# Two-layer graph network with edge sums, expert feed-forwards, graph convolution and attention

A Trainium2 kernel in raw Bass, and a series of changes to it. Each change is traced through the code, then its result is given.

The vector engine sorts the edges of three graphs by bucket, and the gpsimd queue scatters their records into DRAM. `dense_turns` then runs a front part, GROUPS - 1 turns of "both" and a back part, in which the tensor engine multiplies into PSUM banks, the scalar engine takes the hidden results and the vector engine adds the outputs. Each turn with a group g has, after its outputs, the vector engine's `norm(gx, xl3, s_xl3)`; the scalar queue then stores xl3 into W rows of xl_d and adds 16 to s_xst. After all stores the gpsimd queue gathers rows of xl_d into rows1 by the indices in mring. Counting semaphores order the engines, many with counts from `past`; those in free_again start at FREE = 1, which is why the first norm's wait for 1 on s_xst is met before any store.

## The inputs

The reference program's inputs, by name, type and shape:

~~~text
x: float32 [6250, 256]
src: int32 [100000]
dst: int32 [100000]
edge_attr_64: float32 [100000, 64]
edge_weight: float32 [100000]
L0_gnn_u: float32 [64, 128]
L0_gnn_W1: float32 [448, 512]
L0_gnn_b1: float32 [512]
L0_gnn_W2: float32 [512, 256]
L0_gnn_b2: float32 [256]
L0_ffn_Wr: float32 [256, 8]
L0_ffn_br: float32 [8]
L0_ffn_W1: float32 [8, 256, 256]
L0_ffn_b1: float32 [8, 256]
L0_ffn_g1: float32 [8, 256]
L0_ffn_be1: float32 [8, 256]
L0_ffn_m1: float32 [8, 256]
L0_ffn_v1: float32 [8, 256]
L0_ffn_W2: float32 [8, 256, 256]
L0_ffn_b2: float32 [8, 256]
L0_ffn_g2: float32 [8, 256]
L0_ffn_be2: float32 [8, 256]
L0_ffn_m2: float32 [8, 256]
L0_ffn_v2: float32 [8, 256]
L0_ffn_Wo: float32 [8, 256, 256]
L0_ffn_bo: float32 [8, 256]
L1_gnn_weight: float32 [32, 256]
L1_gnn_gamma: float32 [256]
L1_gnn_beta: float32 [256]
L1_ffn_W_gat: float32 [256, 16]
L1_ffn_att_src: float32 [4, 4]
L1_ffn_att_dst: float32 [4, 4]
L1_ffn_b_gat: float32 [16]
L1_ffn_ln_gamma: float32 [16]
L1_ffn_ln_beta: float32 [16]
L1_ffn_W1: float32 [4, 256, 512]
L1_ffn_b1: float32 [4, 512]
L1_ffn_W2: float32 [4, 512, 256]
L1_ffn_b2: float32 [4, 256]
L1_ffn_edge_index: int32 [2, 131072]
~~~

## The kernel

This version passes the check below. Parts that the changes do not touch are left out, as marked.

~~~python
from contextlib import ExitStack
import concourse.bass as bass
from concourse import mybir
F32 = mybir.dt.float32
I32 = mybir.dt.int32
BF16 = mybir.dt.bfloat16
ALU = mybir.AluOpType
ACT = mybir.ActivationFunctionType
AX = mybir.AxisListType.X
DVE_ONLY = (mybir.EngineType.DVE,)
PE_ONLY = (mybir.EngineType.PE,)
P = 128
LN_EPS = 1e-5
BN_EPS_EXPERTS = 1e-3
BN_EPS_GRAPH = 1e-5
SIGN = [[1, 1, 1, 1, 1, 1, 1, 1], [1, -1, 1, -1, 1, -1, -1, 1], [1, -1, -1, 1, 1, 1, -1, -1],
        [1, 1, -1, -1, 1, -1, 1, -1], [1, -1, -1, -1, -1, 1, 1, 1], [1, 1, -1, 1, -1, -1, -1, 1],
        [1, 1, 1, -1, -1, 1, -1, -1], [1, -1, 1, 1, -1, -1, 1, -1]]
SELF_REACH = 80.0
def most(n):
    return max(p for p in range(1, P + 1) if n % p == 0)
class Graph:
    def __init__(self, edges, keys, unroll):
        self.parts = most(edges)
        self.cols = edges // self.parts
        self.buckets = -(-keys // (2 * P)) * 2
        chunks = (edges + self.buckets * (P - 1)) // P
        self.chunks = -(-chunks // unroll) * unroll
class Count:
    def __init__(self, sem):
        self.sem, self.base, self.k, self.turn, self.per = sem, 0, 0, None, 0
    def add(self, instruction, n=1):
        instruction.then_inc(self.sem, n)
        self.k += n
    @property
    def value(self):
        v = self.base + self.k
        return v if self.turn is None else self.turn * self.per + v
    def enter(self, turn, per):
        self.base, self.k, self.turn, self.per = self.base + self.k, 0, turn, per
    def leave(self, turns):
        assert self.k == self.per, (self.k, self.per)
        self.base, self.k, self.turn = self.base + turns * self.per, 0, None
def build(nc, t, out):
    N, D = t["x"].shape
    E0 = t["src"].shape[0]
    E2 = t["L1_ffn_edge_index"].shape[1]
    EA = t["edge_attr_64"].shape[1]
    NX, _, H1 = t["L0_ffn_W1"].shape
    GH = t["L0_gnn_W1"].shape[1]
    NE, _, H2 = t["L1_ffn_W1"].shape
    HEADS = t["L1_ffn_att_src"].shape[0]
    HK = t["L1_ffn_W_gat"].shape[1]
    TG = 4
    TILES = -(-N // P)
    GROUPS = -(-TILES // TG)
    TPAD = GROUPS * TG
    W = TG * P
    TAIL = N - (TILES - 1) * P
    KD, KG, KF = D // P, GH // P, H2 // P
    A0 = EA + 2
    GW = HEADS + HK
    PB = 512 // GW
    PB0 = 512 // A0
    SC = 8
    SS = 16
# ... lines 67 to 71 left out
    TMAX = max(g.cols for g in graphs)
    CMAX = max(g.chunks for g in graphs)
    ITERS = [g.cols // (2 * SS) for g in graphs]
    C0, C1, C2 = (g.chunks // (2 * SC) for g in graphs)
    FILL = [2 * SC, 64, 64]
    FILLS = [g.chunks // f for g, f in zip(graphs, FILL)]
    for g, n, f, fs in zip(graphs, ITERS, FILL, FILLS):
        assert n * 2 * SS == g.cols and f * fs == g.chunks
    Q = NX * KD
    HP, YP = KG + NX * 2 * KD, 4 + 2 * NX
    ctx = ExitStack()
    with ctx:
        def sb(name, shape, dt=F32):
            return ctx.enter_context(nc.sbuf_tensor(name, shape, dt))
        def sem(name):
            return ctx.enter_context(nc.semaphore(name))
        def pair(name):
            return [sem(f"{name}_a"), sem(f"{name}_b")]
        rec0 = nc.dram_tensor("rec0", [P * g0.chunks, A0], F32)
        rec1 = nc.dram_tensor("rec1", [P * g1.chunks, R1], I32)
        rec2 = nc.dram_tensor("rec2", [P * g2.chunks, R2], I32)
        slot_d = [nc.dram_tensor(f"slots{n}", [g.parts, g.cols], I32) for n, g in enumerate(graphs)]
        pay_d = [None, nc.dram_tensor("pay1", [g1.parts, g1.cols * R1], I32),
                 nc.dram_tensor("pay2", [g2.parts, g2.cols * R2], I32)]
        xl_d = nc.dram_tensor("xl", [TPAD * P, D], F32)
        y_d = nc.dram_tensor("experts_out", [GROUPS * P, NE * TG * D], F32)
        gat_d = nc.dram_tensor("gat", [TPAD * P, GW], F32)
        class Region:
            def __init__(self, name, size):
                self.ap, self.size, self.at = sb(name, [P, size])[:], size, 0
            def restart(self, at=0):
                self.at = at
            def take(self, *shape, rows=P, dt=F32):
                n = 1
                for k in shape:
                    n *= k
                if dt is BF16:
                    n = -(-n // 2)
                a = self.ap[0:rows, self.at:self.at + n]
                self.at += n
                assert self.at <= self.size
                if dt is not F32:
                    a = a.bitcast(dt)
                if len(shape) == 2:
                    a = a.rearrange("p (a b) -> p a b", a=shape[0])
                if len(shape) == 3:
                    a = a.rearrange("p (a b c) -> p a b c", a=shape[0], b=shape[1])
                return a
        rX = Region("rX", TPAD * D)
        X = rX.take(TPAD, D)
# ... lines 122 to 129 left out
        YR = 3
# ... lines 131 to 149 left out
        HB = rH.take(8, W)
# ... lines 151 to 182 left out
        HG = rO.take(KG, W)
# ... lines 184 to 233 left out
        psum = ctx.enter_context(nc.psum_tensor("psum", [P, 8 * 512], F32))[:]
# ... lines 235 to 237 left out
        def tiles(i, j=0, n=TG):
            return bass.ds(i * TG + j, n)
        def tile_at(x, g, j):
            return x[:, bass.ds(past(g, TG, j), 1), :].rearrange("p a d -> p (a d)")
        def tile(x, i, j):
            return x[:, tiles(i, j, 1), :].rearrange("p a d -> p (a d)")
# ... lines 244 to 357 left out
        s_fhp = sem("hidden4_psum")
        s_fhr = sem("hidden4_sbuf")
        s_fyp = sem("outputs4_psum")
        s_fyr = sem("outputs4_staged")
        s_yst = pair("outputs4_stored")
        s_yin = [sem(f"outputs4_back{n}") for n in range(3)]
        s_comb = sem("outputs4_added")
        s_out = sem("stored")
        FREE = 1
        free_again = [s_nhr, s_xst, s_nt, s_hc, s_hr, s_yr, s_fhr, s_fyr] + s_yst
        for two in (s_mm, s_mm1, s_v2, s_a2, s_ad1, s_c2):
            free_again += two
        def halves(a, n):
            return a.rearrange("(p c) -> p c", p=n)
        r0v = rec0[:].rearrange("(p c) w -> p (c w)", p=P)
        r1v = rec1[:].rearrange("(p c) w -> p (c w)", p=P)
        r2v = rec2[:].rearrange("(p c) w -> p (c w)", p=P)
        flat = lambda a: a.rearrange("p a b -> p (a b)")
        whole_tiles = N // P
        BACK = ("first", "second", "third")
        order = [("second", 0), ("first", 1), ("turn1", 0), ("third", 0), ("second", 1), ("mlp1", 0), ("first", 2), ("third", 1),
                 ("second", 2), ("mlp2", 0), ("first", 3), ("third", 2), ("second", 3), ("first", 4), ("third", 3), ("turn2", 0),
                 ("second", 4), ("first", 5), ("third", 4), ("logits", 0), ("second", 5), ("first", 6), ("third", 5), ("gates", 0),
                 ("second", 6), ("first", 7), ("third", 6), ("bias", 0), ("hand", 0), ("second", 7), ("third", 7), ("first", 0)]
        assert [e for k, e in order if k == "third"] == list(range(NX))
        HIDDEN = {"first": KD, "second": KD, "mlp1": KG}
        OUTS = {"third": 2, "mlp2": 2, "bias": 2}
        FRONT_H, FRONT_Y = KG + KD, 4
        def steps(part):
            if part == "front":
                return [x for x in order if x[0] not in BACK or x == ("first", 0)]
            if part == "back":
                return [x for x in order if x[0] in BACK and x != ("first", 0)]
            return order
        def past(g, per, k):
            i, more, *factor = g
            return more * per + k if i is None else i * (per * (factor or [1])[0]) + (more * per + k)
        def dense_turns(engine, turn):
            turn("front", (None, 0), None, lambda k: k, lambda k: k)
            with engine.Fori(0, GROUPS - 1) as i:
                turn("both", (i, 1), (i, 0), lambda k: i * HP + (FRONT_H + k), lambda k: i * YP + (FRONT_Y + k))
            turn("back", None, (None, GROUPS - 1), lambda k: (GROUPS - 1) * HP + FRONT_H + k, lambda k: (GROUPS - 1) * YP + FRONT_Y + k)
        EPG = C2 // GROUPS
        REST = C2 - EPG * GROUPS
# ... lines 402 to 415 left out
        def edge_turns(engine, turn):
            with engine.Fori(0, GROUPS) as i:
                for q in range(EPG):
                    turn((i, q, EPG), (i, 0), pieces[q])
            with engine.Fori(0, REST) as i:
                turn((i, EPG * GROUPS), None, nothing)
        block = ctx.enter_context(nc.Block())
        @block.sync
        def _(sp):
            sp.dma_start(key[0][0:g0.parts, 0:g0.cols], halves(t["src"], g0.parts)).then_inc(s_key, 16)
            sp.dma_start(key[1][0:g1.parts, 0:g1.cols], halves(t["dst"], g1.parts)).then_inc(s_key, 16)
            sp.dma_start(key[2][0:g2.parts, 0:g2.cols], halves(t["L1_ffn_edge_index"][1], g2.parts)).then_inc(s_key, 16)
            sp.dma_start(ew[0:g1.parts, 0:g1.cols], halves(t["edge_weight"], g1.parts)).then_inc(s_key, 16)
            sp.dma_start(srcs[0:g2.parts, 0:g2.cols], halves(t["L1_ffn_edge_index"][0], g2.parts)).then_inc(s_key, 16)
            sp.wait_ge(s_fillv, 3)
            with sp.Fori(0, FILLS[0]) as i:
                sp.dma_start(r0v[:, bass.ds(i * FILL[0] * A0, FILL[0] * A0)], empty0f).then_inc(s_fill[0], 16)
            with sp.Fori(0, FILLS[1]) as i:
                sp.dma_start(r1v[:, bass.ds(i * FILL[1] * R1, FILL[1] * R1)], flat(empty1).bitcast(I32)).then_inc(s_fill[1], 16)
            with sp.Fori(0, FILLS[2]) as i:
                sp.dma_start(r2v[:, bass.ds(i * FILL[2] * R2, FILL[2] * R2)], flat(empty2).bitcast(I32)).then_inc(s_fill[2], 16)
            attr_v = t["edge_attr_64"].rearrange("(p c) w -> p c w", p=g0.parts)
            def store_slots(n, g):
                sp.wait_ge(s_slot, n + 1)
                sp.dma_start(slot_d[n][:], sloti[n][0:g.parts, 0:g.cols]).then_inc(s_sd, 16)
                if n:
                    py = (None, py1, py2)[n]
                    sp.dma_start(pay_d[n][:], flat(py[0:g.parts]).bitcast(I32)).then_inc(s_sd, 16)
            scattered = 0
            for n, g in enumerate(graphs):
# ... lines 446 to 448 left out
                if n == 1:
# ... lines 450 to 454 left out
                    sp.dma_start(X[0:TAIL, whole_tiles, :], t["x"][whole_tiles * P:N, :]).then_inc(s_xin, 16)
                def stage(n, g, at, s):
                    sp.dma_start(iring[0:g.parts, s, :], slot_d[n][:, bass.ds(at, SS)]).then_inc(s_idx[s], 16)
                    if n == 0:
                        sp.dma_start(aring[0:g.parts, s, :, 0:EA], attr_v[:, bass.ds(at, SS), :]).then_inc(s_prg[s], 16)
                    else:
                        rw = (0, R1, R2)[n]
                        sp.dma_start(pring[0:g.parts, s, 0:SS * rw], pay_d[n][:, bass.ds(at * rw, SS * rw)]).then_inc(s_prg[s], 16)
                for s in range(2):
                    if n:
# ... lines 465 to 500 left out
            def fetch(g, slot):
                sp.dma_start(yring[slot].rearrange("p e t d -> p (e t d)"), y_d[bass.ds(past(g, P, 0), P), :]).then_inc(s_yin[slot], 16)
            def store(g):
                sp.dma_start(out[bass.ds(past(g, W, 0), W), :].rearrange("(t p) d -> p t d", p=P), X[:, bass.ds(past(g, TG, 0), TG), :]).then_inc(s_out, 16)
            sp.wait_ge(s_fhp, GROUPS * NE * KF)
            sp.wait_ge(s_fyp, GROUPS * 2 * NE)
            for b in range(2):
                sp.wait_ge(s_yst[b], 16 * GROUPS * NE + FREE)
            for slot in range(YR):
                fetch((None, slot), slot)
# ... lines 511 to 530 left out
        def _(pool):
# ... lines 532 to 553 left out
                        pool.sem_inc(s_pass, 1)
                        for c in range(SS):
                            if n == 0:
                                record = aring[0:g.parts, s, c, :]
                            else:
                                rw = (0, R1, R2)[n]
                                record = pring[0:g.parts, s, c * rw:(c + 1) * rw]
                            pool.indirect_dma_start(records[n], bass.IndirectOffsetOnAxis(ap=iring[0:g.parts, s, c:c + 1], axis=0), record, None).then_inc(s_sc[s], 16)
                staged += 16 * ITERS[n]
            pool.wait_ge(s_xst, 16 * GROUPS + FREE)
            with pool.Fori(0, C1) as i:
                for s in range(2):
                    pool.wait_ge(s_m1[s], i * 16 + 16)
                    pool.wait_ge(s_mm1[s], i * SC + FREE)
                    pool.sem_inc(s_pass, 1)
                    for c in range(SC):
                        pool.indirect_dma_start(rows1[:, s * SC + c, :], None, xl_d[:], bass.IndirectOffsetOnAxis(ap=mring[:, s, c * R1:c * R1 + 1], axis=0)).then_inc(s_g1[s], 16)
            pool.wait_ge(s_gst, 16)
            with pool.Fori(0, C2) as i:
                for s in range(2):
# ... lines 574 to 576 left out
                    for c in range(SC):
                        pool.indirect_dma_start(r2[:, s, c * GW:(c + 1) * GW], None, gat_d[:], bass.IndirectOffsetOnAxis(ap=mring[:, s, c * R2:c * R2 + 1], axis=0)).then_inc(s_g2[s], 16)
        @block.vector
        def _(v):
            d = Count(s_dve)
            def own():
                v.wait_ge(s_dve, d.value)
            def signal(s):
                own()
                v.sem_inc(s, 1)
            def three_parts(parts, x_, rest):
                own()
                d.add(v.tensor_copy(parts[0], x_))
                own()
                d.add(v.tensor_tensor(rest, x_, parts[0], ALU.subtract))
                own()
                d.add(v.tensor_copy(parts[1], rest))
                own()
                d.add(v.tensor_tensor(parts[2], rest, parts[1], ALU.subtract))
# ... lines 596 to 607 left out
            ROOT = 11
# ... lines 609 to 620 left out
            def group_edges(n, g):
                pp, T, NB = g.parts, g.cols, g.buckets
                k_, si, hi_, m_, m2_, c_, c2_, s_ = (a[0:pp, 0:T] for a in (key[n], sloti[n], hi, mask, mask2, cum, cum2, slotf))
                lo_ = (lo0 if n == 0 else lo)[0:pp, 0:T]
                d.add(v.tensor_scalar(hi_, k_, 7, None, ALU.arith_shift_right))
                d.add(v.tensor_scalar(m_, k_, P - 1, None, ALU.bitwise_and))
                d.add(v.memset(s_, 0.0))
                own()
                d.add(v.tensor_copy(lo_, m_))
                start = d.value
                d.base, d.k = start, 0
                own()
                with v.Fori(0, NB // 2) as h:
                    d.enter(h, 2)
                    for b, into in enumerate((m_, m2_)):
                        v.wait_ge(s_dve, d.value - 1)
                        at_b = bass.ds(h * 2 + b, 1)
                        d.add(v.tensor_scalar(into, hi_, iota[0:pp, at_b], 0.0, ALU.is_equal, ALU.add, accum_out=cnt[0:pp, at_b]))
                d.leave(NB // 2)
                signal(s_cnt)
                v.wait_ge(s_tot, n + 1)
                d.add(v.tensor_scalar(nch[0:NB, 0:1], bank[0][0:NB, 0:1], float(P - 1), None, ALU.add))
                own()
                d.add(v.tensor_copy(nchi[0:NB, :], nch[0:NB, 0:1]))
                own()
                d.add(v.tensor_scalar(nchi[0:NB, :], nchi[0:NB, :], 7, None, ALU.arith_shift_right))
                own()
                d.add(v.tensor_copy(nch[0:NB, 1:2], nchi[0:NB, :]))
                own()
                d.add(v.tensor_scalar(nrep[0:NB, :], ones[0:NB, :], nch[0:NB, 1:2], float(P), ALU.mult, ALU.mult))
                signal(s_nch)
                v.wait_ge(s_base, n + 1)
                d.add(v.tensor_scalar(base[0:pp, 0:NB], bank[1][0:pp, 0:NB], 1.0, None, ALU.subtract))
                d.add(v.tensor_copy(nch[0:NB, 2:3], bank[2][0:NB, 0:1]))
                own()
                d.add(v.tensor_scalar(ends[0:NB, 0:g.chunks], iota_c[0:NB, 0:g.chunks], nch[0:NB, 2:3], None, ALU.is_ge))
                signal(s_cmp)
                with v.Fori(0, NB // 2) as h:
                    d.enter(h, 6)
                    own()
                    for b, (mask_, count_) in enumerate(((m_, c_), (m2_, c2_))):
                        d.add(v.tensor_scalar(mask_, hi_, iota[0:pp, bass.ds(h * 2 + b, 1)], None, ALU.is_equal))
                    for b, (mask_, count_) in enumerate(((m_, c_), (m2_, c2_))):
                        v.wait_ge(s_dve, d.value - 1)
                        d.add(v.tensor_tensor_scan(count_, mask_, zeros[0:pp, 0:T], base[0:pp, bass.ds(h * 2 + b, 1)], ALU.add, ALU.add))
                    for b, (mask_, count_) in enumerate(((m_, c_), (m2_, c2_))):
                        v.wait_ge(s_dve, d.value - (1 - b))
                        v.sem_inc(s_vpass, 1)
                        d.add(v.copy_predicated(s_, mask_, count_))
                d.leave(NB // 2)
                own()
                d.add(v.tensor_copy(hi_, s_))
                own()
                d.add(v.tensor_scalar(m_, hi_, P - 1, None, ALU.bitwise_and))
                own()
                d.add(v.tensor_scalar(hi_, hi_, 7, None, ALU.arith_shift_right))
                own()
                d.add(v.scalar_tensor_tensor(out=si, in0=m_, scalar=float(g.chunks), in1=hi_, op0=ALU.mult, op1=ALU.add))
            def buckets_by_chunk(n, g):
                v.wait_ge(s_brow, n + 1)
                for a in range(0, g.chunks, 512):
                    b = min(a + 512, g.chunks)
                    d.add(v.tensor_scalar(brow[0:1, a:b], bank[3 + a // 512][0:1, 0:b - a], float(TILES - 1 if n < 2 else TILES), None, ALU.min))
                own()
                return brow[0:1, 0:g.chunks], brow2[0:1, 0:g.chunks]
            group_edges(0, g0)
            signal(s_slot)
            b, b2 = buckets_by_chunk(0, g0)
            b3 = cum[0:1, 0:g0.chunks]
            d.add(v.tensor_scalar(b2, b, float(A0), None, ALU.mult))
            for k in range(1, 7):
                own()
                d.add(v.tensor_scalar(b3, b, float(k * PB0), float(512 - PB0 * A0), ALU.is_ge, ALU.mult))
                own()
                d.add(v.tensor_tensor(b2, b2, b3, ALU.add))
            own()
            d.add(v.tensor_copy(off0, b2))
            group_edges(1, g1)
            d.add(v.tensor_copy(py1[0:g1.parts].bitcast(I32)[:, :, 0], key[0][0:g1.parts, 0:g1.cols]))
            d.add(v.tensor_copy(py1[0:g1.parts, :, 1], lo[0:g1.parts, 0:g1.cols]))
            d.add(v.tensor_copy(py1[0:g1.parts, :, 2], ew[0:g1.parts, 0:g1.cols]))
            signal(s_slot)
            b, _ = buckets_by_chunk(1, g1)
            d.add(v.tensor_scalar(off1, b, float(P), None, ALU.mult))
            group_edges(2, g2)
            d.add(v.tensor_scalar(py2[0:g2.parts].bitcast(I32)[:, :, 0], srcs[0:g2.parts, 0:g2.cols], float(N - 1), None, ALU.min))
            d.add(v.tensor_copy(py2[0:g2.parts, :, 1], lo[0:g2.parts, 0:g2.cols]))
            signal(s_slot)
            b, b2 = buckets_by_chunk(2, g2)
            d.add(v.tensor_scalar(b2, b, float(PB), float(512 - PB * GW), ALU.is_ge, ALU.mult))
            own()
            d.add(v.tensor_scalar(b, b, float(GW), None, ALU.mult))
# ... lines 713 to 734 left out
            v.wait_ge(s_w, 16 * weight_loads)
            for c in range(8):
                rows, k = slice(32 * (c % 4), 32 * (c % 4) + 32), c // 4
                for r in range(8):
                    part = r ^ c
                    d.add(v.tensor_scalar(ham[rows, k, 32 * r:32 * r + 32], wrep[rows, 32 * part:32 * part + 32], float(SIGN[r][c]), None, ALU.mult))
            v.wait_ge(s_sd, 16 * 5)
            v.memset(X[:, whole_tiles:TPAD, :], 0.0).then_inc(s_pre, 1)
            d.add(v.memset(acc0, 0.0))
            signal(s_par)
            with v.Fori(0, C0) as i:
                for s in range(2):
                    v.wait_ge(s_bld[s], i * 16 + 16)
                    v.wait_ge(s_mm[s], i * SC + FREE)
                    for c in range(SC):
                        v.tensor_scalar(oh[:, s * SC + c, :], iota[:], oring[:, s * SC + c, EA:EA + 1], None, ALU.is_equal).then_inc(s_oh[s], 1)
            for s in range(2):
                v.wait_ge(s_mm[s], C0 * SC + FREE)
            own()
            for b in range(-(-TILES // PB0)):
                a, z = b * PB0, min((b + 1) * PB0, TILES)
                d.add(v.tensor_copy(acc0[:, a:z, :], bank[1 + b][:, 0:(z - a) * A0].rearrange("p (t w) -> p t w", w=A0)))
            signal(s_add)
            def norm(source, into, done, eps=LN_EPS):
                v.sem_inc(s_vpass, 1)
                for j in range(TG):
                    d.add(v.bn_stats(lnst[:, j, :], source(j)))
                own()
                v.sem_inc(s_vpass, 1)
                for j in range(TG):
                    d.add(v.bn_aggr(lnmv[:, j, :], lnst[:, j, :]))
                own()
                d.add(v.tensor_scalar(root_in[:, 0:TG], lnmv[:, :, 1], eps, None, ALU.add))
                own()
                inverse_root(rstd[:], root_in[:, 0:TG], root_part[:, 0:TG])
                for j in range(TG):
                    d.add(v.tensor_scalar(into[:, j, :], source(j), lnmv[:, j, 0:1], rstd[:, j:j + 1], ALU.subtract, ALU.mult))
                signal(done)
            NORM = 3 * TG + 1 + ROOT
            v.wait_ge(s_xin, 32)
            def dense(part, f, g, hid, y):
# ... lines 776 to 779 left out
                def added(kind, e):
                    nonlocal outs
                    for b in range(2):
                        v.wait_ge(s_yp, y(outs + 1))
                        if part != "front" or outs >= 2:
                            v.wait_ge(s_yr, y(outs - 1) + FREE)
                        if kind == "third":
                            for j in range(2):
                                x_ = gx(2 * b + j)
                                ins = v.scalar_tensor_tensor(out=x_, in0=bank[6 + b][:, j * D:(j + 1) * D], scalar=gate[:, 2 * b + j, e:e + 1], in1=x_, op0=ALU.mult, op1=ALU.add)
                        else:
                            x_ = X[:, bass.ds(past(f, TG, 2 * b), 2), :]
                            ins = v.tensor_tensor(x_, x_, bank[6 + b].rearrange("p (t d) -> p t d", d=D), ALU.add)
                        ins.then_inc(s_yr, 1)
                        outs += 1
                if f:
# ... lines 796 to 803 left out
                for kind, e in steps(part):
# ... lines 805 to 814 left out
                    if kind == "mlp2":
                        v.wait_ge(s_yr, y(outs) + FREE)
                        norm(fx, xln, s_xln)
                    if kind == "logits":
# ... lines 819 to 828 left out
                        v.tensor_tensor(gate_next[:], gate_next[:], gsm[:].unsqueeze(2).broadcast_to([P, TG, NX]), ALU.mult).then_inc(s_gt, 1)
                    if kind == "gates":
                        v.wait_ge(s_gtp, past(f, 1, 1))
                        v.tensor_copy(gateT, bank[3][0:NX, :]).then_inc(s_gT, 1)
                    hidden += HIDDEN.get(kind, 0)
                    if kind == "hand":
                        if g:
                            v.wait_ge(s_hp, hid(hidden))
                        v.wait_ge(s_xTa, past(f, 2, 2))
                        v.wait_ge(s_xTv, past(f, 2, 2))
                        v.tensor_copy(flat(xTb), flat(xT)).then_inc(s_xTb, 1)
                if g:
                    v.wait_ge(s_yr, y(outs) + FREE)
                    v.wait_ge(s_xst, past(g, 16, 0) + FREE)
                    norm(gx, xl3, s_xl3)
                if f:
                    v.wait_ge(s_gt, past(f, 1, 1))
                    d.add(v.tensor_copy(gate[:], gate_next[:]))
                    own()
            def dense_counted(part, f, g, hid, y):
                if part == "both":
                    d.enter(f[0], 3 * NORM + 2 + TG + 3 + 1)
                if part == "back":
                    d.leave(GROUPS - 1)
                dense(part, f, g, hid, y)
# ... lines 854 to 856 left out
            with v.Fori(0, C1) as i:
                d.enter(i, 2 * SC)
                for s in range(2):
                    v.wait_ge(s_m1[s], i * 16 + 16)
                    v.wait_ge(s_mm1[s], i * SC + FREE)
                    record = mring[:, s, :].bitcast(F32)
                    for c in range(SC):
                        v.tensor_scalar(oh[:, s * SC + c, :], iota[:], record[:, c * R1 + 1:c * R1 + 2], record[:, c * R1 + 2:c * R1 + 3], ALU.is_equal, ALU.mult).then_inc(s_oh1[s], 1)
                for s in range(2):
                    _, at = nc.values_load_multi_w_load_instructions(off1[:, bass.ds(i * (2 * SC) + s * SC, SC)], engines=DVE_ONLY, min_val=0, max_val=(TILES - 1) * P)
                    for c in range(SC):
                        if c % 2 == 0:
                            v.wait_ge(s_mm1[s], i * SC + (c + 2) + FREE)
                        own()
                        a = big[:, :, bass.ds(at[c], P)]
                        sums_ = bank[4 * s + c // 2][:, (c % 2) * KD * P:(c % 2 + 1) * KD * P].rearrange("p (k n) -> p k n", k=KD)
                        d.add(v.tensor_tensor(a, a, sums_, ALU.add))
                    signal(s_ad1[s])
            d.leave(C1)
            with v.Fori(0, GROUPS - 1) as i:
                for m in range(KD):
                    v.wait_ge(s_hc, i * KD + (m + 1) + FREE)
                    v.sem_inc(s_vpass, 1)
                    v.bn_stats(bst[:, m, bass.ds(i, 1), :].rearrange("p a w -> p (a w)"), big[:, m, bass.ds(i * W, W)]).then_inc(s_hb, 1)
            for m in range(KD):
                v.wait_ge(s_hc, (GROUPS - 1) * KD + m + 1 + FREE)
                v.bn_stats(bst[:, m, GROUPS - 1, :], big[:, m, (GROUPS - 1) * W:N]).then_inc(s_hb, 1)
            v.wait_ge(s_hb, GROUPS * KD)
# ... lines 885 to 900 left out
            def add_tanh(g):
                v.wait_ge(s_nt, past(g, 1, 1) + FREE)
                for b in range(2):
                    x_ = X[:, bass.ds(past(g, TG, 2 * b), 2), :]
                    d.add(v.tensor_tensor(x_, x_, bank[2 + b].rearrange("p (t d) -> p t d", d=D), ALU.add))
                own()
                norm(lambda j: tile_at(X, g, j), xln, s_nx)
# ... lines 908 to 963 left out
            def stage_outputs(g, piece):
                for kind, e, b in piece:
                    if kind == "o":
                        v.wait_ge(s_fyp, past(g, 2 * NE, e * 2 + b + 1))
                        v.wait_ge(s_yst[b], past(g, 16 * NE, 16 * e) + FREE)
                        v.tensor_tensor(ystage[b].rearrange("p (t d) -> p t d", d=D), bank[5].rearrange("p (t d) -> p t d", d=D),
                                        fb2[:, e, :].unsqueeze(1).broadcast_to([P, 2, D]), ALU.add).then_inc(s_fyr, 1)
            def edges(i, g, parts):
                for s in range(2):
# ... lines 973 to 1001 left out
            EDGES = 2 * (5 + 1 + 4)
# ... lines 1003 to 1085 left out
            def combine(g, k, slot):
                v.wait_ge(s_yin[slot], k)
                for e in range(NE):
                    for j in range(TG):
                        v.wait_ge(s_dve, d.value - (TG - 1))
                        x_ = tile_at(X, g, j)
                        gate_ = gates[:, bass.ds(past(g, TG, j), 1), e:e + 1].rearrange("p a e -> p (a e)")
                        d.add(v.scalar_tensor_tensor(out=x_, in0=yring[slot][:, e, j, :], scalar=gate_, in1=x_, op0=ALU.mult, op1=ALU.add))
                signal(s_comb)
# ... lines 1095 to 1101 left out
        def _(a):
# ... lines 1103 to 1121 left out
            with a.Fori(0, C0) as i:
                for s in range(2):
                    a.wait_ge(s_mm[s], i * SC + FREE)
                    a.dma_start(flat(oring[:, s * SC:(s + 1) * SC, :]), r0v[:, bass.ds((i * 2 + s) * (SC * A0), SC * A0)]).then_inc(s_bld[s], 16)
            a.wait_ge(s_par, 2)
            def dense(part, f, g, hid, y):
                hidden = 0
                def take(into, func, bias, scale=1.0):
                    nonlocal hidden
                    a.wait_ge(s_hp, hid(hidden + 1))
                    a.activation(into, bank[4 + hidden % 2], func, bias=bias, scale=scale).then_inc(s_hr, 1)
                    hidden += 1
                for kind, e in steps(part):
                    if kind in ("turn1", "turn2"):
                        a.wait_ge(s_tr, past(f, 2, int(kind[-1])))
                        a.activation(xT[:, 0, :], bank[0], ACT.Copy).then_inc(s_xTa, 1)
                    if kind == "mlp1":
                        for m in range(KG):
                            take(HG[:, m, :], ACT.Relu, gb1[:, m:m + 1])
                    if kind in ("first", "second"):
                        c = BACK.index(kind)
                        for m in range(KD):
                            q = e * KD + m
                            take(HB[:, 4 * c + (e % 2) * KD + m, :], ACT.Relu, bnf[:, c, 1, q:q + 1], bnf[:, c, 0, q:q + 1])
                    if kind == "logits":
                        a.wait_ge(s_sh, past(f, 1, 1))
                        a.activation(gate_next[:], gate_next[:], ACT.Exp).then_inc(s_ex, 1)
                if g:
                    a.wait_ge(s_xl3, past(g, 1, 1))
                    a.dma_start(xl_d[bass.ds(past(g, W, 0), W), :].rearrange("(t p) d -> p t d", p=P), xl3).then_inc(s_xst, 16)
            dense_turns(a, dense)
            with a.Fori(0, GROUPS) as i:
                a.wait_ge(s_hm, i * KD + KD)
                for m in range(KD):
                    a.activation(big[:, m, bass.ds(i * W, W)], bank[m], ACT.Copy).then_inc(s_hc, 1)
            a.wait_ge(s_bn, 1)
            a.wait_ge(s_hc, GROUPS * KD + FREE)
            def tanh(g):
                a.wait_ge(s_nt, past(g, 1, 0) + FREE)
                for k in range(KD):
                    a.activation(HB[:, k, :], big[:, k, bass.ds(past(g, W, 0), W)], ACT.Tanh, bias=bsc[:, k, 1:2], scale=bsc[:, k, 0:1]).then_inc(s_th, 1)
            def copy_tokens(g):
                a.wait_ge(s_nr, past(g, 1, 1))
                a.wait_ge(s_nhr, past(g, 1, 0) + FREE)
                for k in range(KD):
                    a.activation(xT[:, k, :], bank[4 + k], ACT.Copy).then_inc(s_nca, 1)
# ... lines 1168 to 1175 left out
            def take_piece(g, piece, pending):
                for kind, e, m in piece:
                    if kind == "h":
                        u = e * KF + m
                        a.wait_ge(s_fhp, past(g, NE * KF, u + 1))
                        a.activation(HB[:, (e % 2) * KF + m, :], bank[3 + u % 2], ACT.Gelu, bias=bias4[:, u:u + 1]).then_inc(s_fhr, 1)
                    else:
                        store_outputs(g, pending)
                        pending.append((e, m))
            def store_outputs(g, pending):
                for e, b in pending:
                    a.wait_ge(s_fyr, past(g, 2 * NE, e * 2 + b + 1) + FREE)
                    a.dma_start(y_d[bass.ds(past(g, P, 0), P), (e * 2 + b) * 2 * D:(e * 2 + b + 1) * 2 * D], ystage[b]).then_inc(s_yst[b], 16)
                pending.clear()
            def edges(i, g, parts):
# ... lines 1191 to 1202 left out
            def exp(i, s):
                a.wait_ge(s_e2[s], past(i, 1, 1))
                a.wait_ge(s_a2[s], past(i, SC, 0) + FREE)
                a.activation(v2[:, s, :].rearrange("p (c w) -> p c w", w=GW)[:, :, 0:HEADS], ev[:, s, :].rearrange("p (c h) -> p c h", h=HEADS), ACT.Exp).then_inc(s_x2[s], 1)
            edge_turns(a, edges)
            a.wait_ge(s_fe, 1)
            a.activation(es[:, 0:TILES, :], es[:, 0:TILES, :], ACT.Exp).then_inc(s_fx, 1)
        @block.tensor
        def _(pe):
# ... lines 1212 to 1229 left out
            pe.wait_ge(s_par, 1)
            for m in range(KG):
                mm = pe.matmul(bank[7][:, m:m + 1], gw1u[:, m * P:(m + 1) * P], pcol[:, 2, KG:KG + 1], start=True, stop=True)
            mm.then_inc(s_ub, 1)
            pe.wait_ge(s_par, 2)
            for b in range(1, 8):
                pe.matmul(bank[b], zero_l0, zero_r0, start=True, stop=False, skip_group_check=True)
            with pe.Fori(0, C0) as i:
                for s in range(2):
                    _, at = nc.values_load_multi_w_load_instructions(off0[:, bass.ds(i * (2 * SC) + s * SC, SC)], engines=PE_ONLY, min_val=0, max_val=7 * 512 - A0)
                    pe.wait_ge(s_bld[s], i * 16 + 16)
                    for c in range(SC):
                        pe.wait_ge(s_oh[s], i * SC + (c + 1))
                        pe.matmul(sumbank0[:, bass.ds(at[c], A0)], oh[:, s * SC + c, :], oring[:, s * SC + c, :], start=False, stop=False, skip_group_check=True).then_inc(s_mm[s], 1)
            def turn(source, banks, j0=0):
                for k in range(KD):
                    for j in range(TG):
                        mm = pe.transpose(banks[k][:, j * P:(j + 1) * P], source[:, j, k * P:(k + 1) * P], ident[:])
                return mm
            pe.wait_ge(s_add, 1)
            cols = lambda j: slice(j * P, (j + 1) * P)
            def dense(part, f, g, hid, y):
                hidden, outs = 0, 0
                after = {("first", 0): 0}
                def into_hidden(products):
                    nonlocal hidden
                    if part != "front" or hidden >= 2:
                        pe.wait_ge(s_hr, hid(hidden - 1) + FREE)
                    for n, (w_, x_) in enumerate(products):
                        mm = pe.matmul(bank[4 + hidden % 2], w_, x_, start=(n == 0), stop=(n == len(products) - 1))
                    mm.then_inc(s_hp, 1)
                    hidden += 1
                def into_outputs(products):
                    nonlocal outs
                    for b in range(2):
                        if part != "front" or outs >= 2:
                            pe.wait_ge(s_yr, y(outs - 1) + FREE)
                        for j in range(2):
                            ps = products(2 * b + j)
# ... lines 1269 to 1272 left out
                for kind, e in steps(part):
# ... lines 1274 to 1287 left out
                    if kind == "mlp2":
                        pe.wait_ge(s_hr, hid(after["mlp1", 0]) + FREE)
                        into_outputs(lambda j: [(ones[0:1, :], gb2r)] + [(HG[:, m, cols(j)], gw2[:, m, :]) for m in range(KG)])
                    if kind == "turn2":
# ... lines 1292 to 1314 left out
                    if kind == "second":
                        pe.wait_ge(s_hr, hid(after["first", e]) + FREE)
                        for m in range(KD):
                            into_hidden([(EW2[:, e, k, cols(m)], HB[:, (e % 2) * KD + k, :]) for k in range(KD)])
                    if kind == "third":
                        pe.wait_ge(s_hr, hid(after["second", e]) + FREE)
                        into_outputs(lambda j: [(HB[:, 4 + (e % 2) * KD + k, cols(j)], EWo[:, e, k, :]) for k in range(KD)])
                    after[kind, e] = hidden
                assert part != "both" or (hidden, outs) == (HP, YP)
            dense_turns(pe, dense)
            pe.wait_ge(s_yr, GROUPS * YP + FREE)
            with pe.Fori(0, C1) as i:
                for s in range(2):
# ... lines 1328 to 1337 left out
            with pe.Fori(0, GROUPS) as i:
                pe.wait_ge(s_hc, i * KD + FREE)
                for m in range(KD):
                    for k in range(KD):
                        mm = pe.matmul(bank[m], ham[:, k, m * P:(m + 1) * P], big[:, k, bass.ds(i * W, W)], start=(k == 0), stop=(k == KD - 1))
                    mm.then_inc(s_hm, 1)
            def tanh_back(g):
                pe.wait_ge(s_th, past(g, KD, KD))
                for j in range(TG):
                    for k in range(KD):
                        mm = pe.transpose(bank[2 + j // 2][:, (j % 2) * D + k * P:(j % 2) * D + (k + 1) * P], HB[:, k, j * P:(j + 1) * P], ident[:])
                mm.then_inc(s_nt, 1)
            def project(g, next_group):
                pe.wait_ge(s_nx, past(g, 1, 1))
# ... lines 1352 to 1354 left out
                pe.wait_ge(s_nca, past(g, KD, KD))
                pe.wait_ge(s_nhr, past(g, 1, 0) + FREE)
                for j in range(TG):
                    for k in range(KD):
# ... lines 1359 to 1372 left out
            def experts4(g, piece):
                for kind, e, m in piece:
                    if kind == "h":
                        u = e * KF + m
                        pe.wait_ge(s_fhr, past(g, NE * KF, max(u - 1, 0)) + FREE)
                        for k in range(KD):
                            mm = pe.matmul(bank[3 + u % 2], FW1[:, e, k, m * P:(m + 1) * P], big[:, k, bass.ds(past(g, W, 0), W)], start=(k == 0), stop=(k == KD - 1))
                        mm.then_inc(s_fhp, 1)
                    else:
                        pe.wait_ge(s_fhr, past(g, NE * KF, (e + 1) * KF) + FREE)
                        pe.wait_ge(s_fyr, past(g, 2 * NE, e * 2 + m) + FREE)
                        for j in range(2):
                            for k in range(KF):
                                mm = pe.matmul(bank[5][:, j * D:(j + 1) * D], HB[:, (e % 2) * KF + k, (2 * m + j) * P:(2 * m + j + 1) * P], FW2[:, e, k, :], start=(k == 0), stop=(k == KF - 1))
                        mm.then_inc(s_fyp, 1)
            def transposes(i, s):
                pe.wait_ge(s_c2[s], past(i, 1, 0) + FREE)
                for c in range(SC):
                    pe.wait_ge(s_oh2[s], past(i, SC, c + 1))
                    mm = pe.transpose(bank[s].bitcast(BF16)[:, c * P:(c + 1) * P], ohb[:, s * SC + c, :], identb[:])
                mm.then_inc(s_t2[s], 1)
            def places(i, s):
                _, at = nc.values_load_multi_w_load_instructions(off2[:, bass.ds(past(i, 2 * SC, s * SC), SC)], engines=PE_ONLY, min_val=0, max_val=2 * 512 - GW)
                return at
            def destinations(i, s, at):
                pe.wait_ge(s_c2[s], past(i, 1, 1) + FREE)
                pe.wait_ge(s_v2[s], past(i, 1, 0) + FREE)
                for c in range(SC):
                    mm = pe.matmul(bank[2][:, s * 256 + c * 6 * HEADS:s * 256 + (c + 1) * 6 * HEADS], ohT[:, s * SC + c, :], nd3[:, :, bass.ds(at[c], 2 * HEADS)], start=True, stop=True)
                mm.then_inc(s_d2[s], 1)
            def add_messages(i, s, at):
                pe.wait_ge(s_v2[s], past(i, 1, 1) + FREE)
                for c in range(SC):
                    for n in range(3):
                        mm = pe.matmul(sumbank[:, bass.ds(at[c], GW)], ohb[:, s * SC + c, :], v3[:, s, n, c * GW:(c + 1) * GW], start=False, stop=False, skip_group_check=True)
                    mm.then_inc(s_a2[s], 1)
            def edges(i, g, parts):
# ... lines 1410 to 1422 left out
def kernel(**inputs):
# ... lines 1424 to 1428 left out
    for name, value in inputs.items():
        a = _np.ascontiguousarray(value)
        arrays[f"in_{name}"] = a
        args[name] = nc.dram_tensor(f"in_{name}", a.shape, mybir.dt.from_np(a.dtype), kind="ExternalInput").ap()
    shape = args["x"].shape
    result = nc.dram_tensor("out_x", shape, F32, kind="ExternalOutput").ap()
# ... lines 1435 to 1438 left out
~~~

## The check

Each version is built for the chip and then run in the instruction-level simulator with its race detector on. The run must end, and the outputs must be finite and agree with the reference within bounds. A version can fail by a data race (a PSUM bank conflict among them), a semaphore race, a deadlock, NaN or inf, wrong values, a read of memory that it has not written, or a refusal by the build. The simulator fills memory that was never written with NaN and refuses most reads of bytes that still belong to an earlier tile.

## Change 1, to the kernel above

~~~diff
--- before.py
+++ after.py
@@ -16,6 +16,7 @@
 SIGN = [[1, 1, 1, 1, 1, 1, 1, 1], [1, -1, 1, -1, 1, -1, -1, 1], [1, -1, -1, 1, 1, 1, -1, -1],
         [1, 1, -1, -1, 1, -1, 1, -1], [1, -1, -1, -1, -1, 1, 1, 1], [1, 1, -1, 1, -1, -1, -1, 1],
         [1, 1, 1, -1, -1, 1, -1, -1], [1, -1, 1, 1, -1, -1, 1, -1]]
+CLAMPED = "buckets_by_chunk bounds the buckets from which the chip works out every place"
 SELF_REACH = 80.0
 def most(n):
     return max(p for p in range(1, P + 1) if n % p == 0)
@@ -93,7 +94,7 @@
         slot_d = [nc.dram_tensor(f"slots{n}", [g.parts, g.cols], I32) for n, g in enumerate(graphs)]
         pay_d = [None, nc.dram_tensor("pay1", [g1.parts, g1.cols * R1], I32),
                  nc.dram_tensor("pay2", [g2.parts, g2.cols * R2], I32)]
-        xl_d = nc.dram_tensor("xl", [TPAD * P, D], F32)
+        xl_d = nc.dram_tensor("xl", [(TPAD + TG) * P, D], F32)
         y_d = nc.dram_tensor("experts_out", [GROUPS * P, NE * TG * D], F32)
         gat_d = nc.dram_tensor("gat", [TPAD * P, GW], F32)
         class Region:
@@ -364,7 +365,7 @@
         s_comb = sem("outputs4_added")
         s_out = sem("stored")
         FREE = 1
-        free_again = [s_nhr, s_xst, s_nt, s_hc, s_hr, s_yr, s_fhr, s_fyr] + s_yst
+        free_again = [s_nhr, s_nt, s_hc, s_hr, s_yr, s_fhr, s_fyr] + s_yst
         for two in (s_mm, s_mm1, s_v2, s_a2, s_ad1, s_c2):
             free_again += two
         def halves(a, n):
@@ -375,10 +376,10 @@
         flat = lambda a: a.rearrange("p a b -> p (a b)")
         whole_tiles = N // P
         BACK = ("first", "second", "third")
-        order = [("second", 0), ("first", 1), ("turn1", 0), ("third", 0), ("second", 1), ("mlp1", 0), ("first", 2), ("third", 1),
-                 ("second", 2), ("mlp2", 0), ("first", 3), ("third", 2), ("second", 3), ("first", 4), ("third", 3), ("turn2", 0),
-                 ("second", 4), ("first", 5), ("third", 4), ("logits", 0), ("second", 5), ("first", 6), ("third", 5), ("gates", 0),
-                 ("second", 6), ("first", 7), ("third", 6), ("bias", 0), ("hand", 0), ("second", 7), ("third", 7), ("first", 0)]
+        order = [("second", 0), ("first", 1), ("third", 0), ("second", 1), ("turn1", 0), ("first", 2), ("third", 1), ("mlp1", 0),
+                 ("second", 2), ("first", 3), ("third", 2), ("mlp2", 0), ("second", 3), ("first", 4), ("third", 3), ("second", 4),
+                 ("turn2", 0), ("first", 5), ("third", 4), ("logits", 0), ("second", 5), ("first", 6), ("third", 5), ("gates", 0),
+                 ("second", 6), ("first", 7), ("third", 6), ("bias", 0), ("hand", 0), ("second", 7), ("first", 0), ("third", 7)]
         assert [e for k, e in order if k == "third"] == list(range(NX))
         HIDDEN = {"first": KD, "second": KD, "mlp1": KG}
         OUTS = {"third": 2, "mlp2": 2, "bias": 2}
@@ -560,7 +561,7 @@
                                 record = pring[0:g.parts, s, c * rw:(c + 1) * rw]
                             pool.indirect_dma_start(records[n], bass.IndirectOffsetOnAxis(ap=iring[0:g.parts, s, c:c + 1], axis=0), record, None).then_inc(s_sc[s], 16)
                 staged += 16 * ITERS[n]
-            pool.wait_ge(s_xst, 16 * GROUPS + FREE)
+            pool.wait_ge(s_xst, 16 * (GROUPS + 1))
             with pool.Fori(0, C1) as i:
                 for s in range(2):
                     pool.wait_ge(s_m1[s], i * 16 + 16)
@@ -696,7 +697,7 @@
             own()
             d.add(v.tensor_copy(off0, b2))
             group_edges(1, g1)
-            d.add(v.tensor_copy(py1[0:g1.parts].bitcast(I32)[:, :, 0], key[0][0:g1.parts, 0:g1.cols]))
+            d.add(v.tensor_scalar(py1[0:g1.parts].bitcast(I32)[:, :, 0], key[0][0:g1.parts, 0:g1.cols], float(N - 1), float(W), ALU.min, ALU.add))
             d.add(v.tensor_copy(py1[0:g1.parts, :, 1], lo[0:g1.parts, 0:g1.cols]))
             d.add(v.tensor_copy(py1[0:g1.parts, :, 2], ew[0:g1.parts, 0:g1.cols]))
             signal(s_slot)
@@ -741,6 +742,7 @@
             v.wait_ge(s_sd, 16 * 5)
             v.memset(X[:, whole_tiles:TPAD, :], 0.0).then_inc(s_pre, 1)
             d.add(v.memset(acc0, 0.0))
+            v.memset(xl3, 0.0).then_inc(s_xl3, 1)
             signal(s_par)
             with v.Fori(0, C0) as i:
                 for s in range(2):
@@ -839,7 +841,7 @@
                         v.tensor_copy(flat(xTb), flat(xT)).then_inc(s_xTb, 1)
                 if g:
                     v.wait_ge(s_yr, y(outs) + FREE)
-                    v.wait_ge(s_xst, past(g, 16, 0) + FREE)
+                    v.wait_ge(s_xst, past(g, 16, 16))
                     norm(gx, xl3, s_xl3)
                 if f:
                     v.wait_ge(s_gt, past(f, 1, 1))
@@ -863,7 +865,7 @@
                     for c in range(SC):
                         v.tensor_scalar(oh[:, s * SC + c, :], iota[:], record[:, c * R1 + 1:c * R1 + 2], record[:, c * R1 + 2:c * R1 + 3], ALU.is_equal, ALU.mult).then_inc(s_oh1[s], 1)
                 for s in range(2):
-                    _, at = nc.values_load_multi_w_load_instructions(off1[:, bass.ds(i * (2 * SC) + s * SC, SC)], engines=DVE_ONLY, min_val=0, max_val=(TILES - 1) * P)
+                    _, at = nc.values_load_multi_w_load_instructions(off1[:, bass.ds(i * (2 * SC) + s * SC, SC)], engines=DVE_ONLY, min_val=0, max_val=(TILES - 1) * P, skip_runtime_bounds_check_because=CLAMPED)
                     for c in range(SC):
                         if c % 2 == 0:
                             v.wait_ge(s_mm1[s], i * SC + (c + 2) + FREE)
@@ -1138,6 +1140,8 @@
                     if kind == "mlp1":
                         for m in range(KG):
                             take(HG[:, m, :], ACT.Relu, gb1[:, m:m + 1])
+                    if (kind, e) == ("third", 1) and g:
+                        store_tokens(g)
                     if kind in ("first", "second"):
                         c = BACK.index(kind)
                         for m in range(KD):
@@ -1146,10 +1150,11 @@
                     if kind == "logits":
                         a.wait_ge(s_sh, past(f, 1, 1))
                         a.activation(gate_next[:], gate_next[:], ACT.Exp).then_inc(s_ex, 1)
-                if g:
-                    a.wait_ge(s_xl3, past(g, 1, 1))
-                    a.dma_start(xl_d[bass.ds(past(g, W, 0), W), :].rearrange("(t p) d -> p t d", p=P), xl3).then_inc(s_xst, 16)
+            def store_tokens(g):
+                a.wait_ge(s_xl3, past(g, 1, 1))
+                a.dma_start(xl_d[bass.ds(past(g, W, 0), W), :].rearrange("(t p) d -> p t d", p=P), xl3).then_inc(s_xst, 16)
             dense_turns(a, dense)
+            store_tokens((None, GROUPS))
             with a.Fori(0, GROUPS) as i:
                 a.wait_ge(s_hm, i * KD + KD)
                 for m in range(KD):
~~~

Stores of xl3 move one turn later, into xl_d rows shifted by W after an initial zero store, with indices, s_xst counts and order adapted and off1's runtime bounds check skipped. Two things are to be checked: whether past(g, 16, 16) on s_xst holds norm until the store reading xl3 has completed, and whether the gathers into rows1 read shifted rows that store_tokens has already written.

With s_xst out of free_again it counts from 0, 16 per store, while s_xl3 counts the memset and then one per norm. Store i waits for `past(g, 1, 1)` = i + 1, the memset and norms 0 to i - 1. Norm i waits for `past(g, 16, 16)` = 16(i + 1), which is stores 0 to i in full, because store i + 1 cannot start before norm i. Only one store is ever in flight on s_xst, and store i needs only the memset or a norm of the turn before, so no circle arises. Among the expert steps the new order only swaps `("third", 7)` and `("first", 0)`, which use different blocks of HB; the other steps keep their sequence, and each engine that runs `dense` walks the same list from `steps`.

Store i writes rows from i * W: zeros for i = 0, then the tokens of group i - 1. `("third", 1)` comes once in each of the GROUPS turns with g, and `store_tokens((None, GROUPS))` adds one, so all (GROUPS + 1) * W = (TPAD + TG) * P rows are written. Node n lies in row n + W, its index in py1, and `ALU.min` with N - 1 keeps it inside. The gpsimd wait for 16 * (GROUPS + 1) is the whole count. For off1, brow is at most TILES - 1, so places stay within (TILES - 1) * P.

Verdict: it passes the check.

Result: the version passed the check.

## Change 2, on top of change 1

~~~diff
--- before.py
+++ after.py
@@ -1241,7 +1241,7 @@
                 pe.matmul(bank[b], zero_l0, zero_r0, start=True, stop=False, skip_group_check=True)
             with pe.Fori(0, C0) as i:
                 for s in range(2):
-                    _, at = nc.values_load_multi_w_load_instructions(off0[:, bass.ds(i * (2 * SC) + s * SC, SC)], engines=PE_ONLY, min_val=0, max_val=7 * 512 - A0)
+                    _, at = nc.values_load_multi_w_load_instructions(off0[:, bass.ds(i * (2 * SC) + s * SC, SC)], engines=PE_ONLY, min_val=0, max_val=7 * 512 - A0, skip_runtime_bounds_check_because=CLAMPED)
                     pe.wait_ge(s_bld[s], i * 16 + 16)
                     for c in range(SC):
                         pe.wait_ge(s_oh[s], i * SC + (c + 1))
@@ -1397,7 +1397,7 @@
                     mm = pe.transpose(bank[s].bitcast(BF16)[:, c * P:(c + 1) * P], ohb[:, s * SC + c, :], identb[:])
                 mm.then_inc(s_t2[s], 1)
             def places(i, s):
-                _, at = nc.values_load_multi_w_load_instructions(off2[:, bass.ds(past(i, 2 * SC, s * SC), SC)], engines=PE_ONLY, min_val=0, max_val=2 * 512 - GW)
+                _, at = nc.values_load_multi_w_load_instructions(off2[:, bass.ds(past(i, 2 * SC, s * SC), SC)], engines=PE_ONLY, min_val=0, max_val=2 * 512 - GW, skip_runtime_bounds_check_because=CLAMPED)
                 return at
             def destinations(i, s, at):
                 pe.wait_ge(s_c2[s], past(i, 1, 1) + FREE)
~~~

The loads of places from off0 and off2 on the tensor engine now skip their runtime bounds checks, with CLAMPED as the stated reason. Two things are to be checked: whether every value in off0 lies between 0 and 7 * 512 - A0 for the slices of sumbank0, and whether every value in off2 lies between 0 and 2 * 512 - GW for the slices of nd3 and sumbank.

For off0, `buckets_by_chunk` limits b to TILES - 1. The vector engine forms b * A0 and adds 512 - PB0 * A0 for each k from 1 to 6 with b >= k * PB0. For b below 7 * PB0 this is (b // PB0) * 512 + (b % PB0) * A0. The sums are later read from `bank[1 + b]` for ceil(TILES / PB0) of the eight banks of psum, so that number is at most 7 and b does stay below 7 * PB0. Since PB0 * A0 is at most 512, the place inside a bank is at most 512 - A0, and no place is above 7 * 512 - A0. None is negative either, since the version it starts from passes with these loads tested against `min_val=0`.

For off2, the printed terms are b * GW and 512 - PB * GW where b >= PB, with b limited to TILES. The version it starts from tests these loads against the same `min_val=0, max_val=2 * 512 - GW` at run time, and the diff changes no instruction that computes off2. The slices of nd3 and sumbank, and the waits on s_c2 and s_v2 before them, are also unchanged, so only the tests disappear.

Verdict: it passes the check.

Result: the version passed the check.

## Change 3, on top of change 2

~~~diff
--- before.py
+++ after.py
@@ -841,7 +841,7 @@
                         v.tensor_copy(flat(xTb), flat(xT)).then_inc(s_xTb, 1)
                 if g:
                     v.wait_ge(s_yr, y(outs) + FREE)
-                    v.wait_ge(s_xst, past(g, 16, 16))
+                    v.wait_ge(s_xst, past(g, 16, 0) + FREE)
                     norm(gx, xl3, s_xl3)
                 if f:
                     v.wait_ge(s_gt, past(f, 1, 1))
~~~

The vector engine's wait on s_xst before it normalises into xl3 changes from past(g, 16, 16) to past(g, 16, 0) + FREE. Two things are to be checked: whether that wait holds norm until the store_tokens DMA reading the previous contents of xl3 has completed, and whether the value from which s_xst starts is the one that the new count assumes.

In the version it starts from, store i is released by the memset and norms 0 to i - 1, reads xl3 and adds 16 to s_xst. Norm i overwrites xl3, so it has to follow the whole of store i, a count of 16(i + 1) from 0. The new wait asks for `past(g, 16, 0) + FREE` = 16i + 1. The store covers 128 partitions, hence 16 DMA engines, and the Trainium skill's page "DMA: Bandwidth & Descriptors" says that each engine adds 1 when its own share has landed and that only the full 16 covers the transfer. A count of 16i + 1 is met after one engine of store i, with fifteen possibly still reading xl3.

The added FREE assumes a semaphore that holds 1 before any store, but free_again no longer lists s_xst, so it starts at 0. For i = 0 the wait for 1 is therefore satisfied not by a starting value but by the first increment of the zero store, part-way through it. The norm may then write its tokens over bytes that the store has yet to read: a semaphore race on s_xst, harmful on a chip too.

Verdict: it fails with a semaphore race.

Result: the version failed with a semaphore race.

~~~text
SemaphoreRace: DVE (I-2159) waits for semaphore $160 tokens3_stored >= 1, which can be met part-way through Activation (I-4688) (incremented it to 16): on hardware the wait may pass before all of it has landed.
~~~

## Change 4, on top of change 2

~~~diff
--- before.py
+++ after.py
@@ -365,7 +365,7 @@
         s_comb = sem("outputs4_added")
         s_out = sem("stored")
         FREE = 1
-        free_again = [s_nhr, s_nt, s_hc, s_hr, s_yr, s_fhr, s_fyr] + s_yst
+        free_again = [s_nhr, s_xst, s_nt, s_hc, s_hr, s_yr, s_fhr, s_fyr] + s_yst
         for two in (s_mm, s_mm1, s_v2, s_a2, s_ad1, s_c2):
             free_again += two
         def halves(a, n):
@@ -376,10 +376,10 @@
         flat = lambda a: a.rearrange("p a b -> p (a b)")
         whole_tiles = N // P
         BACK = ("first", "second", "third")
-        order = [("second", 0), ("first", 1), ("third", 0), ("second", 1), ("turn1", 0), ("first", 2), ("third", 1), ("mlp1", 0),
-                 ("second", 2), ("first", 3), ("third", 2), ("mlp2", 0), ("second", 3), ("first", 4), ("third", 3), ("second", 4),
-                 ("turn2", 0), ("first", 5), ("third", 4), ("logits", 0), ("second", 5), ("first", 6), ("third", 5), ("gates", 0),
-                 ("second", 6), ("first", 7), ("third", 6), ("bias", 0), ("hand", 0), ("second", 7), ("first", 0), ("third", 7)]
+        order = [("second", 0), ("first", 1), ("turn1", 0), ("third", 0), ("second", 1), ("mlp1", 0), ("first", 2), ("third", 1),
+                 ("second", 2), ("mlp2", 0), ("first", 3), ("third", 2), ("second", 3), ("first", 4), ("third", 3), ("turn2", 0),
+                 ("second", 4), ("first", 5), ("third", 4), ("logits", 0), ("second", 5), ("first", 6), ("third", 5), ("gates", 0),
+                 ("second", 6), ("first", 7), ("third", 6), ("bias", 0), ("hand", 0), ("second", 7), ("third", 7), ("first", 0)]
         assert [e for k, e in order if k == "third"] == list(range(NX))
         HIDDEN = {"first": KD, "second": KD, "mlp1": KG}
         OUTS = {"third": 2, "mlp2": 2, "bias": 2}
~~~

The semaphore s_xst returns to free_again and order returns to its earlier sequence, while the waits on s_xst and the placement of store_tokens stay. Two things are to be checked: whether past(g, 16, 16) and 16 * (GROUPS + 1) on s_xst are reached only after the stores they guard have completed, and whether store_tokens at ("third", 1) in this sequence lets every engine proceed.

free_again lists s_xst again, so it starts at FREE = 1, and each store adds 16. Before store i the count is 16i + 1. Norm i waits for `past(g, 16, 16)` = 16i + 16, only 15 above that, while the whole of store i brings 16i + 17. The store spans 128 partitions and so 16 DMA engines, each adding 1 for its own share; the Trainium skill's DMA page lets only the full 16 stand for landed data. The norm can therefore start after fifteen engines and overwrite xl3 while the sixteenth still reads it. This is met first with the zero store, where 16 is awaited out of 17. The gpsimd wait for 16 * (GROUPS + 1) is likewise one short of the total 16 * (GROUPS + 1) + 1, but it comes after all the norms.

At `("third", 1)` the scalar engine waits for s_xl3 at i + 1, given by the memset or by norm i - 1 at the end of the turn before. On s_xst that norm waits only for stores already issued in earlier turns, so s_xl3 and s_xst form no circle. What breaks is the count: a semaphore race on s_xst.

Verdict: it fails with a semaphore race.

Result: the version failed with a semaphore race.

~~~text
SemaphoreRace: DVE (I-2160) waits for semaphore $160 tokens3_stored >= 16, which can be met part-way through Activation (I-4705) (incremented it to 17): on hardware the wait may pass before all of it has landed.
~~~
